# A change to a kernel

A Trainium2 kernel in raw Bass. Each change is traced through the code before it is run; then its result is given, and at the end why.

## The inputs

From the reference program:

~~~python
kernel_name = 'mk_cond_resid_d4_seqx_r8_59fc8a'
~~~

The reference program's inputs, by name, type and shape:

~~~text
x: float32 [2, 512, 128]
cond_8: float32 [2, 8]
L0_cond_W_base: float32 [128, 128]
L0_cond_b_base: float32 [128]
L0_cond_As: float32 [8, 16, 128]
L0_cond_Bs: float32 [8, 128, 16]
L1_cond_skill_gate: float32 [8, 128, 512]
L1_cond_skill_up: float32 [8, 128, 512]
L1_cond_skill_down: float32 [8, 512, 128]
L1_cond_shared_gate: float32 [128, 512]
L1_cond_shared_up: float32 [128, 512]
L1_cond_shared_down: float32 [512, 128]
L2_cond_weight: float32 [8, 128, 128]
L2_cond_mask: float32 [128, 128]
L2_cond_bias: float32 [128]
L3_cond_weight: float32 [8, 128, 128]
L3_cond_mask: float32 [128, 128]
L3_cond_bias: float32 [128]
~~~

## The kernel

This version passes the check below. Lines that stand in the diff are not repeated here, as marked.

~~~python
from contextlib import ExitStack
import concourse.bass as bass
from concourse import mybir
ALU = mybir.AluOpType
ACT = mybir.ActivationFunctionType
AX_X = mybir.AxisListType.X
F32 = mybir.dt.float32
F32R = mybir.dt.float32r
BF16 = mybir.dt.bfloat16
U32 = mybir.dt.uint32
P = 128
LORA_SCALING = 32.0 / 16
def cond_resid_kernel(
    nc: bass.Bass,
    x: bass.AP,
    cond: bass.AP,
    w_base: bass.AP,
    b_base: bass.AP,
    lora_a: bass.AP,
    lora_b: bass.AP,
    skill_gate: bass.AP,
    skill_up: bass.AP,
    skill_down: bass.AP,
    shared_gate: bass.AP,
    shared_up: bass.AP,
    shared_down: bass.AP,
    w_l2: bass.AP,
    mask_l2: bass.AP,
    bias_l2: bass.AP,
    w_l3: bass.AP,
    mask_l3: bass.AP,
    bias_l3: bass.AP,
    out: bass.AP,
):
    B, T, D = x.shape
    E = cond.shape[1]
    R = lora_a.shape[1]
    I = skill_gate.shape[2]
    assert D == P and E * R == P and T == 4 * P and B == 2
    NT = T // P
    NC = I // P
    UNITS = [(b, k) for b in range(B) for k in range(3)]
    STEPS = len(UNITS) * NC
    HALF = STEPS // B
    GATES = 2
    UPS = 3
    GELUS = 3
# ... lines 48 to 53 stand in the diff
    with ctx:
        def sb(name, shape, dt=F32):
            return ctx.enter_context(nc.sbuf_tensor(name, shape, dt))
# ... lines 57 to 69 stand in the diff
        w0_hi = sb("w0_hi", [P, P], F32R)
        w0_lo = sb("w0_lo", [P, P], F32R)
        bias0 = sb("bias0", [P, 1])
        cond_col = sb("cond_col", [P, B])
        cond_row = sb("cond_row", [P, B, E])
        own_group = sb("own_group", [P, 1, E])
# ... lines 76 to 88 stand in the diff
        x1_lo = sb("x1_lo", [P, B, T], F32R)
        w_raw = sb("w_raw", [P, NSETS, 3, I])
# ... lines 91 to 96 stand in the diff
        mask_nat = sb("mask_nat", [P, 2, 1, P])
        wmask = sb("wmask", [P, 2, B, P])
        wres = sb("wres", [P, 2, B, P])
        a3T = sb("a3T", [P, B, P])
        w23 = sb("w23", [P, B, P])
        bias2_col = sb("bias2_col", [P, 1])
# ... lines 103 to 108 stand in the diff
            return ctx.enter_context(nc.psum_tensor(name, [P, T], F32))
        gate_ps = [bank(f"gate_ps{i}") for i in range(GATES)]
        up_ps = [bank(f"up_ps{i}") for i in range(UPS)]
# ... lines 112 to 119 stand in the diff
        fold_ps = misc_ps
        out_ps = [[acc_ps[0], misc_ps], [gate_ps[0], gate_ps[1]]]
        x_in = [sem(f"x_in{b}") for b in range(B)]
        condrow_in = sem("condrow_in")
        lora_a_in = sem("lora_a_in")
        lora_b_in = sem("lora_b_in")
        wbase_in = sem("wbase_in")
        bias0_in = sem("bias0_in")
        w_in = [[sem(f"w_in{s}_{m}") for m in range(3)] for s in range(NSETS)]
        gw_in = sem("gw_in")
        mask_in = sem("mask_in")
        bias2_in = sem("bias2_in")
        bias3_in = sem("bias3_in")
        out_done = sem("out_done")
        tiny_ready = sem("tiny_ready")
        ident_ready = sem("ident_ready")
        xT_ps_ready = sem("xT_ps_ready")
        xT_by_dve = sem("xT_by_dve")
        xT_by_act = sem("xT_by_act")
        bT_ps_ready = sem("bT_ps_ready")
        bT_w_ready = sem("bT_w_ready")
        w0_ps_ready = sem("w0_ps_ready")
        w0_ready = sem("w0_ready")
        xT_hi_ready = sem("xT_hi_ready")
        xT_lo_ready = sem("xT_lo_ready")
        w0_hi_ready = sem("w0_hi_ready")
        w0_lo_ready = sem("w0_lo_ready")
        x1_ps_ready = sem("x1_ps_ready")
        x1_hi_ready = sem("x1_hi_ready")
# ... lines 149 to 155 stand in the diff
        gate_ready = sem("gate_ready")
        up_ready = sem("up_ready")
        gelu_done = sem("gelu_done")
        h_ready = sem("h_ready")
        h_hi_ready = sem("h_hi_ready")
        h_lo_ready = sem("h_lo_ready")
        down_done = sem("down_done")
        select_step = sem("select_step")
        wsum_step = sem("wsum_step")
        wmask_ready = sem("wmask_ready")
        wres_ready = sem("wres_ready")
        a3_ps_ready = sem("a3_ps_ready")
        a3_ready = sem("a3_ready")
        w23_ps_ready = sem("w23_ps_ready")
        w23_ready = sem("w23_ready")
        bias23_ready = sem("bias23_ready")
# ... lines 172 to 181 stand in the diff
            return slice(half * n, (half + 1) * n)
# ... lines 183 to 195 stand in the diff
                         shared_down.rearrange("(c p) d -> p c d", p=P)).then_inc(w_in[0][2], 16)
            sp.dma_start(x_nat[:, 1], x_v[1]).then_inc(x_in[1], 16)
            def fetch_experts(b):
                for k in range(2):
                    e = sp.value_load(top_idx[0:1, b, k:k + 1], min_val=0, max_val=E - 1)
                    s = weight_set(b, k + 1)
                    sp.dma_start(w_raw[:, s, 0], skill_gate[bass.ds(e, 1)].rearrange("a h i -> (a h) i")) \
                        .then_inc(w_in[s][0], 16)
                    sp.dma_start(w_raw[:, s, 1], skill_up[bass.ds(e, 1)].rearrange("a h i -> (a h) i")) \
                        .then_inc(w_in[s][1], 16)
                    sp.dma_start(w_raw[:, s, 2].rearrange("p (c d) -> p c d", c=NC),
                                 skill_down[bass.ds(e, 1)].rearrange("a (c p) d -> p (a c) d", p=P)) \
                        .then_inc(w_in[s][2], 16)
            sp.wait_ge(topk_step, 2 * B + 1)
            fetch_experts(0)
            for layer, (w, m) in enumerate([(w_l2, mask_l2), (w_l3, mask_l3)]):
                sp.dma_start(mask_nat[:, layer, 0], m).then_inc(mask_in, 16)
                sp.dma_start(gw[:, layer], w.rearrange("g o t -> o g t")).then_inc(gw_in, 16)
            sp.dma_start(bias2_col[:], bias_l2.rearrange("(p a) -> p a", a=1)).then_inc(bias2_in, 16)
            sp.dma_start(bias3_row[:, 0], bias_l3.partition_broadcast(P)).then_inc(bias3_in, 16)
            fetch_experts(1)
            out_v = out.rearrange("b (p n) d -> b p n d", n=NT)
# ... lines 218 to 227 stand in the diff
        def _(pool):
            nc.gpsimd.memset(tiny[:], 0.0).then_inc(tiny_ready, 1)
            nc.gpsimd.memset(ident[:], 0.0).then_inc(ident_ready, 1)
            pool.wait_ge(ident_ready, 1)
            nc.gpsimd.affine_select(out=ident[:], in_=ident[:], compare_op=ALU.not_equal, fill=1.0, base=0,
                                    pattern=[[-1, P]], channel_multiplier=1).then_inc(ident_ready, 1)
            def split_lo(ws, m):
                pool.wait_ge(w_in[ws][m], 16)
                pool.wait_ge(w_hi_ready, 3 * ws + m + 1)
                nc.gpsimd.tensor_tensor(w_lo[:, ws, m], w_raw[:, ws, m], w_hi[:, ws, m].bitcast(F32),
                                        ALU.subtract).then_inc(w_lo_ready, 1)
            def x1_whole(b):
                pool.wait_ge(x1_hi_ready, x1_halves(b))
                pool.wait_ge(x1_lo_ready, x1_halves(b))
                nc.gpsimd.tensor_tensor(x1[:, b], x1_hi[:, b].bitcast(F32), x1_lo[:, b].bitcast(F32), ALU.add) \
                    .then_inc(x1_ready, 1)
            for m in range(3):
                split_lo(0, m)
            for s in range(STEPS):
                if s in SPLIT_AT:
                    split_lo(*SPLIT_AT[s])
                if s == ROW1_SPLIT + 1:
                    pool.wait_ge(w0_ready, 2)
                    pool.wait_ge(w0_hi_ready, 1)
                    nc.gpsimd.tensor_tensor(w0_lo[:], w0_eff[:, 1], w0_hi[:].bitcast(F32), ALU.subtract) \
                        .then_inc(w0_lo_ready, 1)
                if s == ROW1_AT:
                    x1_whole(0)
                if s == HALF + 1:
                    x1_whole(1)
                if s == MASK_AT:
                    pool.wait_ge(wmask_ready, 1)
                    pool.wait_ge(ident_ready, 2)
                    nc.gpsimd.tensor_tensor(wres[:].rearrange("p l b t -> p (l b) t"),
# ... lines 262 to 279 stand in the diff
            def x1_upper(b):
                act.wait_ge(bias0_in, 16)
                for half, bank in enumerate(x1_ps[b]):
                    ts = x1_columns(b, half)
                    act.wait_ge(x1_ps_ready, 2 * b + half + 1)
                    nc.scalar.activation(x1_hi[:, b, ts], bank[:, 0:ts.stop - ts.start], ACT.Identity,
                                         bias=bias0[:, 0:1]).then_inc(x1_hi_ready, 1)
            act.wait_ge(xT_ps_ready, 2)
            nc.scalar.activation(xT[:, T // 2:], xT_ps[0][1][:, T // 2:], ACT.Copy).then_inc(xT_by_act, 1)
            x1_upper(0)
            act.wait_ge(w_hi_ready, 2)
            w_split(0, 2)
# ... lines 292 to 297 stand in the diff
                if s >= 1:
                    h_upper(s - 1)
                if s < STEPS:
                    act.wait_ge(gate_ready, s + 1)
                    if s >= GELUS:
                        act.wait_ge(h_ready, s - GELUS + 1)
                    nc.scalar.activation(gelu_g[:, s % GELUS], gate_ps[s % GATES][:], ACT.Gelu_apprx_tanh) \
                        .then_inc(gelu_done, 1)
                if s in SPLIT_AT:
                    w_split(*SPLIT_AT[s])
# ... lines 308 to 313 stand in the diff
                    x1_upper(1)
                if s == FOLD_AT:
# ... lines 316 to 321 stand in the diff
            for b in range(B):
                nc.vector.max(top_val[:, b], cond_row[:, b]).then_inc(topk_step, 1)
            dve.wait_ge(ident_ready, 2)
# ... lines 325 to 332 stand in the diff
            for b in range(B):
                nc.vector.max_index(top_idx[:, b], top_val[:, b], cond_row[:, b]).then_inc(topk_step, 1)
# ... lines 335 to 342 stand in the diff
            dve.wait_ge(select_step, 3)
            dve.wait_ge(bT_ps_ready, 1)
            weight_lora(0)
# ... lines 346 to 352 stand in the diff
            def x1_lower(b):
                dve.wait_ge(bias0_in, 16)
                for half, bank in enumerate(x1_ps[b]):
                    ts = x1_columns(b, half)
                    dve.wait_ge(x1_hi_ready, 2 * b + half + 1)
                    nc.vector.scalar_tensor_tensor(x1_lo[:, b, ts], bank[:, 0:ts.stop - ts.start], bias0[:, 0:1],
# ... lines 359 to 377 stand in the diff
                    g, b = n // B, n % B
                    scalar = cond_row[:, b, g:g + 1]
                    dve.wait_ge(gw_in, 32)
                    if g == 0:
                        nc.vector.tensor_scalar(wsum_ps[:, :, b], gw[:, :, g], scalar, None, ALU.mult) \
                            .then_inc(wsum_step, 1)
                    else:
                        dve.wait_ge(wsum_step, n - B + 1)
                        nc.vector.scalar_tensor_tensor(wsum_ps[:, :, b], gw[:, :, g], scalar, wsum_ps[:, :, b],
                                                       ALU.mult, ALU.add).then_inc(wsum_step, 1)
            def h_product(s):
                b, k = UNITS[s // NC]
# ... lines 390 to 405 stand in the diff
                m = NT // 2
                dve.wait_ge(out_ps_ready, 2 * b + (half if b == 0 else TAIL_ORDER.index(half)) + 1)
                nc.vector.tensor_tensor(out_sb[:, b, half * m:(half + 1) * m],
                                        out_ps[b][half][:, 0:m * P].rearrange("p (n o) -> p n o", n=m),
# ... lines 410 to 431 stand in the diff
                if s == MASK_AT:
                    dve.wait_ge(mask_in, 32)
                    dve.wait_ge(wsum_step, B * E)
                    nc.vector.tensor_tensor(wmask[:], wsum_ps, mask_nat[:].to_broadcast([P, 2, B, P]), ALU.mult) \
                        .then_inc(wmask_ready, 1)
                if s == W23_AT:
                    dve.wait_ge(w23_ps_ready, 1)
                    nc.vector.tensor_copy(w23[:].rearrange("p b o -> p (b o)"), fold_ps[:, B * P:2 * B * P]) \
                        .then_inc(w23_ready, 1)
                    dve.wait_ge(bias3_in, 16)
                    nc.vector.tensor_tensor(bias23[:], fold_ps[:, 0:B * P].rearrange("p (b o) -> p b o", b=B),
                                            bias3_row[:].to_broadcast([P, B, P]), ALU.add).then_inc(bias23_ready, 1)
                if s == STEPS:
                    dve.wait_ge(bias23_ready, 1)
                    output(0, 0)
# ... lines 447 to 457 stand in the diff
        def _(pe):
            mm = nc.tensor.matmul
            def keep_busy(columns):
                for first in range(0, columns, P):
                    n = min(P, columns - first)
                    mm(busy_ps[:, 0:n], ones_bf16, ones_bf16[:, 0:n], start=True, stop=True)
            def transpose_x(b, ns):
                pe.wait_ge(x_in[b], 16)
                for n in ns:
                    last = nc.tensor.transpose(xT_ps[b][2 * n // NT][:, n * P:(n + 1) * P], x_nat[:, b, n], ident[:])
                last.then_inc(xT_ps_ready, 1)
            def layer0_base(b):
                pe.wait_ge(wbase_in, 16)
                mm(w0_ps[b][:, 0:P], wbase_sb[:], ident[:], start=True, stop=False)
            def layer0_lora(b):
                pe.wait_ge(bT_w_ready, b + 1)
                pe.wait_ge(lora_a_in, 16)
                mm(w0_ps[b][:, 0:P], a_sb[:], bT_w[:, b], start=False, stop=True).then_inc(w0_ps_ready, 1)
            def layer0_row0():
                pe.wait_ge(w0_ready, 1)
                for half, bank in enumerate(x1_ps[0]):
                    ts = x1_columns(0, half)
                    pe.wait_ge((xT_by_dve, xT_by_act)[half], 1)
                    mm(bank[:, 0:ts.stop - ts.start], w0_eff[:, 0], xT[:, ts], start=True, stop=True) \
                        .then_inc(x1_ps_ready, 1)
            def layer0_row1():
                bank = x1_ps[1][0]
                pe.wait_ge(xT_hi_ready, 1)
                pe.wait_ge(w0_hi_ready, 1)
                pe.wait_ge(w0_lo_ready, 1)
                pe.wait_ge(xT_lo_ready, 1)
                mm(bank[:], w0_hi[:], xT_hi[:], start=True, stop=False)
                mm(bank[:], w0_lo[:], xT_hi[:], start=False, stop=False)
                mm(bank[:], w0_hi[:], xT_lo[:], start=False, stop=True).then_inc(x1_ps_ready, 1)
# ... lines 492 to 499 stand in the diff
            layer0_lora(0)
            keep_busy(4 * P)
            layer0_row0()
            HI_HI, HI_LO, LO_HI = range(3)
            def product(s, m, part, start, stop):
                b, k = UNITS[s // NC]
                ws, c = weight_set(b, k), s % NC
                cols = slice(c * P, (c + 1) * P)
                ps = (gate_ps[s % GATES], up_ps[s % UPS])[m]
                if start:
                    if m == 0 and s >= GATES:
                        pe.wait_ge(gelu_done, s - GATES + 1)
                    if m == 1 and s >= UPS:
                        pe.wait_ge(h_lo_ready, s - UPS + 1)
                if part == HI_HI:
                    pe.wait_ge(w_hi_ready, 3 * ws + m + 1)
                    pe.wait_ge(x1_hi_ready, x1_halves(b))
                    last = mm(ps[:], w_hi[:, ws, m, cols], x1_hi[:, b], start=start, stop=stop)
                elif part == HI_LO:
                    pe.wait_ge(w_lo_ready, 3 * ws + m + 1)
                    last = mm(ps[:], w_lo[:, ws, m, cols], x1_hi[:, b], start=start, stop=stop)
                else:
                    pe.wait_ge(x1_lo_ready, x1_halves(b))
                    last = mm(ps[:], w_hi[:, ws, m, cols], x1_lo[:, b], start=start, stop=stop)
                if stop:
                    last.then_inc((gate_ready, up_ready)[m], 1)
            def down_upper(s):
                b, k = UNITS[s // NC]
# ... lines 528 to 552 stand in the diff
                pe.wait_ge(x1_hi_ready, half + 1)
                for s in range(GATES):
                    mm(gate_ps[s][:, ts], w_hi[:, 0, 0, s * P:(s + 1) * P], x1_hi[:, 0, ts],
                       start=half == 0, stop=False)
            for s in range(GATES):
                product(s, 1, HI_HI, True, False)
            for s in range(GATES):
                product(s, 0, LO_HI, False, False)
                product(s, 0, HI_LO, False, True)
            for s in range(GATES):
                product(s, 1, LO_HI, False, False)
            for s in range(GATES):
                product(s, 1, HI_LO, False, True)
            for s in range(GATES, STEPS + LAG):
                if s < STEPS:
                    for m in range(2):
                        product(s, m, HI_HI, True, False)
                        product(s, m, HI_LO, False, False)
                        product(s, m, LO_HI, False, True)
                if s == ROW1_IN:
                    layer0_base(1)
                    layer0_lora(1)
                    transpose_x(1, range(NT))
                if s == ROW1_AT:
                    layer0_row1()
                if s == FOLD_AT:
                    pe.wait_ge(wres_ready, 1)
                    for b in range(B):
                        last = nc.tensor.transpose(fold_ps[:, b * P:(b + 1) * P], wres[:, 1, b], ident[:])
                    last.then_inc(a3_ps_ready, 1)
                if s == W23_AT:
                    pe.wait_ge(a3_ready, 1)
                    pe.wait_ge(bias2_in, 16)
                    for b in range(B):
                        mm(fold_ps[:, (B + b) * P:(B + b + 1) * P], wres[:, 0, b], a3T[:, b], start=True, stop=True)
                    mm(fold_ps[:, 0:B * P], bias2_col[:].to_broadcast([P, P]), a3T[:].rearrange("p b t -> p (b t)"),
                       start=True, stop=True).then_inc(w23_ps_ready, 1)
                if s == OUT0_AT:
                    pe.wait_ge(x2_ready, 1)
                    pe.wait_ge(w23_ready, 1)
                    output(0, 0)
                down_upper(s - LAG)
                down_lower(s - LAG)
            pe.wait_ge(bias23_ready, 1)
            output(0, 1)
            for half in TAIL_ORDER:
                output(1, half)
_INS = ["x", "cond_8", "L0_cond_W_base", "L0_cond_b_base", "L0_cond_As", "L0_cond_Bs",
        "L1_cond_skill_gate", "L1_cond_skill_up", "L1_cond_skill_down",
        "L1_cond_shared_gate", "L1_cond_shared_up", "L1_cond_shared_down",
        "L2_cond_weight", "L2_cond_mask", "L2_cond_bias", "L3_cond_weight", "L3_cond_mask", "L3_cond_bias"]
def kernel(**inputs):
    import numpy as np
    import concourse.bacc as bacc
    from concourse.bass_utils import run_bass_kernel_spmd
    nc = bacc.Bacc("TRN2", target_bir_lowering=False, num_devices=1)
    arrays, args = {}, []
    for name in _INS:
        a = np.ascontiguousarray(inputs[name])
        arrays[f"in_{name}"] = a
        args.append(nc.dram_tensor(f"in_{name}", a.shape, mybir.dt.from_np(a.dtype), kind="ExternalInput").ap())
    args.append(nc.dram_tensor("out", inputs["x"].shape, F32, kind="ExternalOutput").ap())
    cond_resid_kernel(nc, *args)
    r = run_bass_kernel_spmd(nc, [arrays], core_ids=[0])
    return r.results[0]["out"]
~~~

## The check

Each version is built for the chip and then run in the instruction-level simulator with its race detector on. The run must end, and the outputs must be finite and agree with the reference within bounds. A version can fail by a data race, a semaphore race, a deadlock, NaN or inf, wrong values, a read of memory that it has not written, or a refusal by the build. The simulator fills memory that was never written with NaN and refuses most reads of bytes that still belong to an earlier tile.

## Change 1, to the kernel above

~~~diff
--- before.py
+++ after.py
@@ -48,6 +48,7 @@
     H_SLOTS = 4
     LAG = 2
     NSETS = 1 + 2 * B
+    BL = 4
     def weight_set(b, k):
         return 0 if k == 0 else 2 * b + k
     ctx = ExitStack()
@@ -57,13 +58,13 @@
         def sem(name):
             return ctx.enter_context(nc.semaphore(name))
         ident = sb("ident", [P, P])
-        tiny = sb("tiny", [P, 3])
+        tiny = sb("tiny", [P, 2])
         x_nat = sb("x_nat", [P, B, NT, D])
         xT = sb("xT", [P, T])
         xT_hi = sb("xT_hi", [P, T], F32R)
         xT_lo = sb("xT_lo", [P, T], F32R)
         a_sb = sb("a_sb", [P, D])
-        b_nat = sb("b_nat", [P, E, R])
+        b_nat = sb("b_nat", [P // BL, E, BL * R])
         wbase_sb = sb("wbase_sb", [P, D])
         bT_w = sb("bT_w", [P, B, P])
         w0_eff = sb("w0_eff", [P, B, P])
@@ -76,13 +77,8 @@
         cond_own = sb("cond_own", [P, B, E])
         top_val = sb("top_val", [P, B, 8])
         top_idx = sb("top_idx", [P, B, 8], U32)
-        top_dif = sb("top_dif", [P, B, 8])
-        top_exp = sb("top_exp", [P, B, 8])
-        z_sum = sb("z_sum", [P, B, 1])
-        z_inv = sb("z_inv", [P, B, 1])
-        probs = sb("probs", [P, B, 2])
-        pair_sum = sb("pair_sum", [P, B, 1])
-        pair_inv = sb("pair_inv", [P, B, 1])
+        top_dif = sb("top_dif", [P, B, 1])
+        top_tanh = sb("top_tanh", [P, B, 1])
         route_w = sb("route_w", [P, B, 2])
         x1 = sb("x1", [P, B, T])
         x1_hi = sb("x1_hi", [P, B, T], F32R)
@@ -91,6 +87,7 @@
         w_hi = sb("w_hi", [P, NSETS, 3, I], F32R)
         w_lo = sb("w_lo", [P, NSETS, 3, I], F32R)
         gelu_g = sb("gelu_g", [P, GELUS, T])
+        h_last = sb("h_last", [P, T])
         h_hi = sb("h_hi", [P, H_SLOTS, T], F32R)
         h_lo = sb("h_lo", [P, H_SLOTS, T], F32R)
         gw = sb("gw", [P, 2, E, P])
@@ -103,6 +100,7 @@
         bias3_row = sb("bias3_row", [P, 1, P])
         bias23 = sb("bias23", [P, B, P])
         x2T = sb("x2T", [P, B, T])
+        out_raw = sb("out_raw", [P, NT // 2, D])
         out_sb = sb("out_sb", [P, B, NT, D])
         ones_bf16 = nc.const_aps.tensor(1.0, (P, P), BF16)
         def bank(name):
@@ -112,8 +110,8 @@
         acc_ps = [bank(f"acc_ps{b}") for b in range(B)]
         misc_ps = bank("misc_ps")
         busy_ps = acc_ps[1]
-        bT_ps = gate_ps[1]
-        xT_ps = [[gate_ps[0], misc_ps], [acc_ps[1], acc_ps[1]]]
+        bT_ps = misc_ps
+        xT_ps = [[gate_ps[0], gate_ps[1]], [acc_ps[1], acc_ps[1]]]
         w0_ps = [up_ps[0], misc_ps]
         x1_ps = [[up_ps[2], acc_ps[0]], [acc_ps[1]]]
         wsum_ps = misc_ps[:].rearrange("p (l b t) -> p l b t", l=2, b=B)
@@ -149,7 +147,7 @@
         x1_lo_ready = sem("x1_lo_ready")
         x1_ready = sem("x1_ready")
         topk_step = sem("topk_step")
-        top_exp_ready = sem("top_exp_ready")
+        top_tanh_ready = sem("top_tanh_ready")
         route_step = sem("route_step")
         w_hi_ready = sem("w_hi_ready")
         w_lo_ready = sem("w_lo_ready")
@@ -172,10 +170,13 @@
         x2_ready = sem("x2_ready")
         out_ps_ready = sem("out_ps_ready")
         out_ready = sem("out_ready")
+        out_raw_ready = sem("out_raw_ready")
+        out01_ready = sem("out01_ready")
+        out01_done = sem("out01_done")
         SPLIT_AT = {1 + 3 * n + m: (ws, m) for n, ws in enumerate(range(1, NSETS)) for m in range(3)}
-        ROW1_IN, ROW1_SPLIT, ROW1_AT = 2, 3, 6
-        SUMS_AT = {s: 2 if s in (9, 10, 11, 12) else 1 for s in range(5, 17)}
-        MASK_AT, FOLD_AT, W23_AT, OUT0_AT = 17, 19, 21, 23
+        ROW1_IN, ROW1_SPLIT, ROW1_AT = 2, 3, 7
+        SUMS_AT = {s: 2 if s in (7, 9, 11, 13) else 1 for s in range(4, 16)}
+        MASK_AT, X2_AT, FOLD_AT, W23_AT, OUT0_AT = 16, 18, 19, 21, 23
         LAST = STEPS - 1
         def x1_columns(b, half):
             n = T // len(x1_ps[b])
@@ -183,13 +184,15 @@
         def x1_halves(b):
             return sum(len(x1_ps[r]) for r in range(b + 1))
         TAIL_ORDER = (1, 0)
+        HALVES = [slice(0, T // 2), slice(T // 2, T)]
         BUSY_AT_START = 24 * P
         block = ctx.enter_context(nc.Block())
         @block.sync
         def _(sp):
             x_v = x.rearrange("b (p n) d -> b p n d", n=NT)
-            sp.dma_start(b_nat[:], lora_b.rearrange("e o r -> o e r")).then_inc(lora_b_in, 16)
+            sp.dma_start(b_nat[:], lora_b.rearrange("e (q l) r -> q e (l r)", l=BL)).then_inc(lora_b_in, 16)
             sp.dma_start(x_nat[:, 0], x_v[0]).then_inc(x_in[0], 16)
+            sp.dma_start(a_sb[:], lora_a.rearrange("e r c -> (e r) c")).then_inc(lora_a_in, 16)
             sp.dma_start(w_raw[:, 0, 0], shared_gate).then_inc(w_in[0][0], 16)
             sp.dma_start(w_raw[:, 0, 1], shared_up).then_inc(w_in[0][1], 16)
             sp.dma_start(w_raw[:, 0, 2].rearrange("p (c d) -> p c d", c=NC),
@@ -218,10 +221,9 @@
             first, second = slice(0, NT // 2), slice(NT // 2, NT)
             sp.wait_ge(out_ready, 1)
             sp.dma_start(out_v[0][:, first], out_sb[:, 0, first]).then_inc(out_done, 16)
+            sp.wait_ge(out_ready, 2)
+            sp.dma_start(out_v[1][:, second], out_sb[:, 1, second]).then_inc(out_done, 16)
             sp.wait_ge(out_ready, 3)
-            sp.dma_start(out.rearrange("b (p n) d -> p b n d", n=NT)[:, :, second], out_sb[:, :, second]) \
-                .then_inc(out_done, 16)
-            sp.wait_ge(out_ready, 4)
             sp.dma_start(out_v[1][:, first], out_sb[:, 1, first]).then_inc(out_done, 16)
             sp.wait_ge(out_done, 3 * 16)
         @block.gpsimd
@@ -262,18 +264,20 @@
                                             wmask[:].rearrange("p l b t -> p (l b) t"),
                                             ident[:].rearrange("p (a t) -> p a t", a=1).to_broadcast([P, 2 * B, P]),
                                             ALU.add).then_inc(wres_ready, 1)
+            pool.wait_ge(bias23_ready, 1)
+            pool.wait_ge(out_raw_ready, 1)
+            nc.gpsimd.tensor_tensor(out_sb[:, 0, NT // 2:], out_raw[:], bias23[:, 0:1].to_broadcast([P, NT // 2, P]),
+                                    ALU.add).then_inc(out01_ready, 1)
         @block.scalar
         def _(act):
             act.dma_start(cond_row[:].rearrange("p b e -> p (b e)"),
                           cond.rearrange("b e -> (b e)").partition_broadcast(P)).then_inc(condrow_in, 16)
             act.dma_start(wbase_sb[:], w_base).then_inc(wbase_in, 16)
-            act.dma_start(a_sb[:], lora_a.rearrange("e r c -> (e r) c")).then_inc(lora_a_in, 16)
             act.dma_start(bias0[:], b_base.rearrange("(p a) -> p a", a=1)).then_inc(bias0_in, 16)
             act.wait_ge(tiny_ready, 1)
-            nc.scalar.activation(tiny[:, 1:2], tiny[:, 0:1], ACT.Exp)
+            nc.scalar.activation(tiny[:, 1:2], tiny[:, 0:1], ACT.Gelu_apprx_tanh)
             act.wait_ge(topk_step, B + 1)
-            nc.scalar.activation(top_exp[:], top_dif[:], ACT.Exp).then_inc(top_exp_ready, 1)
-            nc.scalar.activation(tiny[:, 2:3], tiny[:, 0:1], ACT.Gelu_apprx_tanh)
+            nc.scalar.activation(top_tanh[:], top_dif[:], ACT.Tanh, scale=0.5).then_inc(top_tanh_ready, 1)
             def w_split(s, m):
                 act.wait_ge(w_in[s][m], 16)
                 nc.scalar.activation(w_hi[:, s, m], w_raw[:, s, m], ACT.Copy).then_inc(w_hi_ready, 1)
@@ -292,6 +296,11 @@
             def h_upper(s):
                 if s >= H_SLOTS:
                     act.wait_ge(down_done, s - H_SLOTS + 1)
+                if s == LAST:
+                    for half, ts in enumerate(HALVES):
+                        act.wait_ge(h_ready, s + half + 1)
+                        nc.scalar.activation(h_hi[:, s % H_SLOTS, ts], h_last[:, ts], ACT.Copy).then_inc(h_hi_ready, 1)
+                    return
                 act.wait_ge(h_ready, s + 1)
                 nc.scalar.activation(h_hi[:, s % H_SLOTS], up_ps[s % UPS][:], ACT.Copy).then_inc(h_hi_ready, 1)
             for s in range(STEPS + 1):
@@ -308,6 +317,7 @@
                 if s == ROW1_SPLIT:
                     act.wait_ge(xT_ps_ready, 3)
                     nc.scalar.activation(xT_hi[:], xT_ps[1][0][:], ACT.Copy).then_inc(xT_hi_ready, 1)
+                if s == ROW1_SPLIT + 1:
                     act.wait_ge(w0_ready, 2)
                     nc.scalar.activation(w0_hi[:], w0_eff[:, 1], ACT.Copy).then_inc(w0_hi_ready, 1)
                 if s == ROW1_AT + 1:
@@ -316,6 +326,13 @@
                     act.wait_ge(a3_ps_ready, 1)
                     nc.scalar.activation(a3T[:].rearrange("p b t -> p (b t)"), fold_ps[:, 0:B * P], ACT.Copy) \
                         .then_inc(a3_ready, 1)
+            act.wait_ge(out_ps_ready, 2)
+            nc.scalar.activation(out_raw[:].rearrange("p n o -> p (n o)"), out_ps[0][1][:, 0:T // 2], ACT.Copy) \
+                .then_inc(out_raw_ready, 1)
+            act.wait_ge(out01_ready, 1)
+            act.dma_start(out.rearrange("b (p n) d -> b p n d", n=NT)[0][:, NT // 2:], out_sb[:, 0, NT // 2:]) \
+                .then_inc(out01_done, 16)
+            act.wait_ge(out01_done, 16)
         @block.vector
         def _(dve):
             dve.wait_ge(condrow_in, 16)
@@ -325,8 +342,8 @@
             nc.vector.reduce_sum(own_group[:], ident[:].rearrange("p (a g o) -> p a g o", a=1, o=R), AX_X) \
                 .then_inc(select_step, 1)
             dve.wait_ge(topk_step, B)
-            nc.vector.tensor_tensor(top_dif[:], top_val[:], top_val[:, :, 0:1].to_broadcast([P, B, 8]),
-                                    ALU.subtract).then_inc(topk_step, 1)
+            nc.vector.tensor_tensor(top_dif[:], top_val[:, :, 1:2], top_val[:, :, 0:1], ALU.subtract) \
+                .then_inc(topk_step, 1)
             dve.wait_ge(select_step, 1)
             nc.vector.tensor_tensor(cond_own[:], cond_row[:], own_group[:].to_broadcast([P, B, E]), ALU.mult) \
                 .then_inc(select_step, 1)
@@ -335,8 +352,10 @@
             dve.wait_ge(select_step, 2)
             nc.vector.reduce_sum(cond_col[:], cond_own[:], AX_X).then_inc(select_step, 1)
             def weight_lora(b):
-                nc.vector.tensor_scalar(bT_w[:, b], bT_ps[:, 0:P], cond_col[:, b:b + 1], LORA_SCALING,
-                                        ALU.mult, ALU.mult).then_inc(bT_w_ready, 1)
+                nc.vector.tensor_scalar(bT_w[:, b].rearrange("p (q l) -> p l q", l=BL),
+                                        bT_ps[:, 0:P].rearrange("p (l q) -> p l q", l=BL),
+                                        cond_col[:, b:b + 1], LORA_SCALING, ALU.mult, ALU.mult) \
+                    .then_inc(bT_w_ready, 1)
             def layer0_weight(b):
                 dve.wait_ge(w0_ps_ready, b + 1)
                 nc.vector.tensor_tensor(w0_eff[:, b], w0_ps[b][:, 0:P], ident[:], ALU.add).then_inc(w0_ready, 1)
@@ -346,7 +365,6 @@
             dve.wait_ge(xT_ps_ready, 1)
             nc.vector.tensor_copy(xT[:, 0:T // 2], xT_ps[0][0][:, 0:T // 2]).then_inc(xT_by_dve, 1)
             layer0_weight(0)
-            weight_lora(1)
             for m in range(2):
                 dve.wait_ge(w_in[0][m], 16)
                 nc.vector.tensor_copy(w_hi[:, 0, m], w_raw[:, 0, m]).then_inc(w_hi_ready, 1)
@@ -359,19 +377,12 @@
                                                    x1_hi[:, b, ts].bitcast(F32), ALU.add, ALU.subtract) \
                         .then_inc(x1_lo_ready, 1)
             x1_lower(0)
+            weight_lora(1)
             def routing_weights():
-                done = [0]
-                def route(instruction):
-                    done[0] += 1
-                    instruction.then_inc(route_step, 1)
-                    dve.wait_ge(route_step, done[0])
-                dve.wait_ge(top_exp_ready, 1)
-                route(nc.vector.reduce_sum(z_sum[:], top_exp[:], AX_X))
-                route(nc.vector.reciprocal(z_inv[:], z_sum[:]))
-                route(nc.vector.tensor_tensor(probs[:], top_exp[:, :, 0:2], z_inv[:].to_broadcast([P, B, 2]), ALU.mult))
-                route(nc.vector.reduce_sum(pair_sum[:], probs[:], AX_X))
-                route(nc.vector.reciprocal(pair_inv[:], pair_sum[:]))
-                route(nc.vector.tensor_tensor(route_w[:], probs[:], pair_inv[:].to_broadcast([P, B, 2]), ALU.mult))
+                dve.wait_ge(top_tanh_ready, 1)
+                for k, sign in enumerate((-0.5, 0.5)):
+                    nc.vector.tensor_scalar(route_w[:, :, k:k + 1], top_tanh[:], sign, 0.5, ALU.mult, ALU.add) \
+                        .then_inc(route_step, 1)
             assert sum(SUMS_AT.values()) == B * E
             def group_sums(first, count):
                 for n in range(first, first + count):
@@ -390,16 +401,30 @@
                 up = up_ps[s % UPS]
                 dve.wait_ge(up_ready, s + 1)
                 dve.wait_ge(gelu_done, s + 1)
-                if k == 0:
+                if k == 1:
+                    dve.wait_ge(route_step, 2)
+                if s == LAST:
+                    for ts in HALVES:
+                        nc.vector.scalar_tensor_tensor(h_last[:, ts], up[:, ts], route_w[:, b, k - 1:k],
+                                                       gelu_g[:, s % GELUS, ts], ALU.mult, ALU.mult).then_inc(h_ready, 1)
+                elif k == 0:
                     nc.vector.tensor_tensor(up[:], up[:], gelu_g[:, s % GELUS], ALU.mult).then_inc(h_ready, 1)
                 else:
                     nc.vector.scalar_tensor_tensor(up[:], up[:], route_w[:, b, k - 1:k], gelu_g[:, s % GELUS],
                                                    ALU.mult, ALU.mult).then_inc(h_ready, 1)
             def h_lower(s):
+                if s >= H_SLOTS:
+                    dve.wait_ge(down_done, s - H_SLOTS + 1)
+                if s == LAST:
+                    for half, ts in enumerate(HALVES):
+                        dve.wait_ge(h_ready, s + half + 1)
+                        dve.wait_ge(h_hi_ready, s + half + 1)
+                        nc.vector.tensor_tensor(h_lo[:, s % H_SLOTS, ts], h_last[:, ts],
+                                                h_hi[:, s % H_SLOTS, ts].bitcast(F32), ALU.subtract) \
+                            .then_inc(h_lo_ready, 1)
+                    return
                 dve.wait_ge(h_ready, s + 1)
                 dve.wait_ge(h_hi_ready, s + 1)
-                if s >= H_SLOTS:
-                    dve.wait_ge(down_done, s - H_SLOTS + 1)
                 nc.vector.tensor_tensor(h_lo[:, s % H_SLOTS], up_ps[s % UPS][:],
                                         h_hi[:, s % H_SLOTS].bitcast(F32), ALU.subtract).then_inc(h_lo_ready, 1)
             def output(b, half):
@@ -410,22 +435,23 @@
                                         bias23[:, b:b + 1].to_broadcast([P, m, P]), ALU.add).then_inc(out_ready, 1)
             routing_weights()
             for s in range(STEPS + 1):
-                if s == ROW1_SPLIT:
-                    dve.wait_ge(bT_w_ready, 2)
-                    layer0_weight(1)
-                    dve.wait_ge(xT_ps_ready, 3)
-                    dve.wait_ge(xT_hi_ready, 1)
-                    nc.vector.tensor_tensor(xT_lo[:], xT_ps[1][0][:], xT_hi[:].bitcast(F32), ALU.subtract) \
-                        .then_inc(xT_lo_ready, 1)
                 if s in SUMS_AT:
                     group_sums(sum(n for t, n in SUMS_AT.items() if t < s), SUMS_AT[s])
                 if s >= 1:
                     h_lower(s - 1)
                 if s < STEPS:
                     h_product(s)
+                if s == ROW1_SPLIT:
+                    dve.wait_ge(bT_w_ready, 2)
+                    layer0_weight(1)
+                if s == ROW1_SPLIT + 1:
+                    dve.wait_ge(xT_ps_ready, 3)
+                    dve.wait_ge(xT_hi_ready, 1)
+                    nc.vector.tensor_tensor(xT_lo[:], xT_ps[1][0][:], xT_hi[:].bitcast(F32), ALU.subtract) \
+                        .then_inc(xT_lo_ready, 1)
                 if s == ROW1_AT + 1:
                     x1_lower(1)
-                if s == HALF + LAG:
+                if s == X2_AT:
                     dve.wait_ge(down_done, HALF)
                     dve.wait_ge(x1_ready, 1)
                     nc.vector.tensor_tensor(x2T[:, 0], acc_ps[0][:], x1[:, 0], ALU.add).then_inc(x2_ready, 1)
@@ -447,11 +473,8 @@
             dve.wait_ge(down_done, STEPS)
             dve.wait_ge(x1_ready, 2)
             for half in TAIL_ORDER:
-                for n in range(half * NT // 2, (half + 1) * NT // 2):
-                    ts = slice(n * P, (n + 1) * P)
-                    nc.vector.tensor_tensor(x2T[:, 1, ts], acc_ps[1][:, ts], x1[:, 1, ts], ALU.add) \
-                        .then_inc(x2_ready, 1)
-            output(0, 1)
+                ts = HALVES[half]
+                nc.vector.tensor_tensor(x2T[:, 1, ts], acc_ps[1][:, ts], x1[:, 1, ts], ALU.add).then_inc(x2_ready, 1)
             for half in TAIL_ORDER:
                 output(1, half)
         @block.tensor
@@ -492,8 +515,11 @@
             keep_busy(BUSY_AT_START)
             pe.wait_ge(ident_ready, 2)
             pe.wait_ge(lora_b_in, 16)
-            nc.tensor.transpose(bT_ps[:, 0:P], b_nat[:].rearrange("p e r -> p (e r)"), ident[:]) \
-                .then_inc(bT_ps_ready, 1)
+            Q = P // BL
+            for l in range(BL):
+                last = nc.tensor.transpose(bT_ps[:, l * Q:(l + 1) * Q], b_nat[:, :, l * R:(l + 1) * R],
+                                           ident[0:Q, 0:Q])
+            last.then_inc(bT_ps_ready, 1)
             transpose_x(0, range(0, NT // 2))
             transpose_x(0, range(NT // 2, NT))
             layer0_base(0)
@@ -528,25 +554,24 @@
                 ws, c, i = weight_set(b, k), s % NC, s % H_SLOTS
                 cols = slice(c * P, (c + 1) * P)
                 pe.wait_ge(w_lo_ready, 3 * ws + 3)
-                pe.wait_ge(h_hi_ready, s + 1)
+                pe.wait_ge(h_hi_ready, s + (len(HALVES) if s == LAST else 1))
                 mm(acc_ps[b][:], w_hi[:, ws, 2, cols], h_hi[:, i], start=s % HALF == 0, stop=False)
                 mm(acc_ps[b][:], w_lo[:, ws, 2, cols], h_hi[:, i], start=False, stop=False)
             def down_lower(s):
                 b, k = UNITS[s // NC]
                 ws, c, i = weight_set(b, k), s % NC, s % H_SLOTS
                 cols = slice(c * P, (c + 1) * P)
-                pe.wait_ge(h_lo_ready, s + 1)
+                pe.wait_ge(h_lo_ready, s + (len(HALVES) if s == LAST else 1))
                 mm(acc_ps[b][:], w_hi[:, ws, 2, cols], h_lo[:, i], start=False, stop=s % HALF == HALF - 1) \
                     .then_inc(down_done, 1)
             def output(b, half):
+                if b == 1:
+                    pe.wait_ge(x2_ready, 2 + TAIL_ORDER.index(half))
                 for j in range(NT // 2):
-                    if b == 1:
-                        pe.wait_ge(x2_ready, 2 + TAIL_ORDER.index(half) * NT // 2 + j)
                     n = half * NT // 2 + j
                     last = mm(out_ps[b][half][:, j * P:(j + 1) * P], x2T[:, b, n * P:(n + 1) * P], w23[:, b],
                               start=True, stop=True)
                 last.then_inc(out_ps_ready, 1)
-            pe.wait_ge(bT_w_ready, 2)
             pe.wait_ge(w_hi_ready, 1)
             for half in range(2):
                 ts = x1_columns(0, half)
~~~

### Trace

1. Hunks in diff order.
- `BL = 4`; `tiny` narrows to [P,2]; `b_nat` becomes [32, E, 4R].
- `top_exp`, `probs`, the sums and their inverses go; `top_dif` [P,B,1] remains and `top_tanh` [P,B,1] is new. New `h_last`, `out_raw`.
- `bT_ps` moves from `gate_ps[1]` to `misc_ps`; `xT_ps[0][1]` moves from `misc_ps` to `gate_ps[1]`.
- Semaphores `top_tanh_ready`, `out_raw_ready`, `out01_ready`, `out01_done` appear. ROW1_AT 7, sums at 4..15, MASK_AT 16, X2_AT 18.
- SP: new `lora_b` layout, `a_sb` load, output stores reordered. Pool and ACT take over output (0,1).
- ACT: Tanh, halved last `h_upper`, `w0_hi` one step later.
- DVE: `weight_lora` permuted, `weight_lora(1)` moved after `x1_lower(0)`, new routing, halved last step, row-1 work moved, x2 in halves.
- PE: four small transposes, new `h_hi_ready`/`h_lo_ready` counts, x2 wait per half, and `pe.wait_ge(bT_w_ready, 2)` removed.

2. Constants. OUT0_AT = 23 and weight splits at 1..15 fit NC = 4, STEPS = 24, HALF = 12, LAST = 23. The sums total 12 + 4 = 16, which is B*E with E = 8, R = 16.

3. LoRA permutation. `b_nat[q,e,l*R+r]` is `lora_b[e,4q+l,r]`. Transpose l puts row (e r), column q at `bT_ps[:, l*32+q]`. `weight_lora` reads "p (l q) -> p l q" and writes "p (q l) -> p l q", so column 4q+l receives output 4q+l. Values are right. The transpose input is a [32,8,16] view; the free dimension is 128 elements, and the Trainium skill's dim-0 partition rule is kept. The skill does not say whether the builder wants a 2-D view here.

4. Routing. With d = v1 - v0, the renormalised top-two softmax gives 0.5 - 0.5 tanh(d/2) and 0.5 + 0.5 tanh(d/2). The signs (-0.5, 0.5) match. `route_step` reaches 2, and `h_product` waits for 2 in every k = 1 unit before reading; k = 2 follows on the same queue.

5. `xT_ps[0][1]` in `gate_ps[1]`. ACT copies it with `xT_by_act`, and `layer0_row0` waits for that on half 1. The later `mm(gate_ps[s][:, ts] ...)` on PE comes after that wait. That overwrite is ordered.

6. `bT_ps` in `misc_ps`. Who next writes those bytes? `w0_ps = [up_ps[0], misc_ps]`, so `layer0_base(1)` at s = ROW1_IN = 2 executes `mm(w0_ps[b][:, 0:P], wbase_sb[:], ident[:], start=True, stop=False)` on columns 0..127 of misc, exactly the columns both `weight_lora` calls read. Its only own wait is `pe.wait_ge(wbase_in, 16)`. `bT_w_ready >= 2` stands in `layer0_lora(1)`, issued after that matmul.

7. Does an earlier PE wait cover the read by `weight_lora(1)`? That read now follows `x1_lower(0)` on DVE. PE waits up to the end of the s = 2 products, apart from those on loads and on `ident_ready`:
- `bT_w_ready >= 1` in `layer0_lora(0)`: covers only `weight_lora(0)`.
- `w0_ready >= 1`, `xT_by_dve`, `xT_by_act`: all earlier on DVE, or on ACT.
- `w_hi_ready` up to 2: DVE copies before `x1_lower(0)`.
- `w_lo_ready` up to 2: Pool, which waits only for those copies and loads.
- `x1_hi_ready >= 2`: ACT.
- `x1_lo_ready >= 2`: `x1_lower(0)`, the instruction just before `weight_lora(1)`. It says nothing of its successor's completion.
- `gelu_done >= 1` for product(2,0): ACT's gelu(0), which waits for `gate_ready` and precedes `h_upper(0)`, so it has no `h_ready` behind it.
- m = 1 at s = 2 has s < UPS, so no `h_lo_ready` wait. `down_upper(0)`, with `h_hi_ready`, is issued after the ROW1_IN block.

8. Could another route close it? `h_ready >= 1` would imply that `weight_lora(1)` was issued first on DVE, but no PE wait before `layer0_base(1)` depends on it. The removed `pe.wait_ge(bT_w_ready, 2)` stood before the gate matmuls and would have ordered this read. So DVE's read of misc and PE's write of the same bank, same columns, have no ordering. The Trainium skill's PSUM page adds that a TensorE write and a VectorE read on one bank and quadrant at once collide, and that the hardware does not arbitrate. In time, a run of matmuls sits between, so the values may well come out right; an ordering is still missing.

9. Remaining misc uses. `layer0_weight(1)` at s = 3 reads misc after `w0_ps_ready >= 2`; `group_sums` first writes at s = 4, later on DVE. FOLD waits for `wres_ready`, which follows `wmask`. `output(0,1)` waits for `bias23_ready`. These hold.

10. Row 1. ACT `xT_hi` at 3 needs PE's s = 2 transposes; DVE forms `w0_eff` at 3 and `xT_lo` at 4; ACT and Pool split `w0` at 4; PE uses everything at 7, and x1 row 1 is first needed at 12. No cycle appears.

11. Last step. `h_ready`, `h_hi_ready` and `h_lo_ready` each go to 24 and 25; readers wait for s+half+1 and PE for s+2 = 25. The h slot is guarded by `down_done >= 20` on both ACT and DVE. Counts agree.

12. Tail. `out_ps_ready` goes 1 (0,0), 2 (0,1), 3 (1,1), 4 (1,0). ACT waits for 2, DVE for 1, 3, 4. `out_ready` reaches 3 and SP stores second then first in that order. Pool waits for `bias23_ready` and `out_raw_ready`, touches SBUF only, and ACT stores after `out01_ready`. `x2_ready` is 1, then 2 and 3, as PE waits. X2 at 18 needs `down_done` 12, reached at PE s = 13. All close.

13. Weighing. One fault stands: the unordered read of `bT_ps` by `weight_lora(1)` against `layer0_base(1)` in `misc_ps`, early in the run. No deadlock or wrong count competes with it. The forecast is a data race reported by the detector; the doubt left is whether the usual spacing hides it.

Verdict before the run: it fails with a data race (chance of passing: 17 in 100).

### Result

The version was refused by the build.

~~~text
AssertionError: matmul: the stationary operand (lhsT) lowers to [[512, 32], [64, 8], [1, 16]], which must be a [K, M] pattern with exactly one free dimension (got 3 dims including the partition dim); slice or rearrange lhsT so its free dims merge (the compiler back end: "RHS AP can only have one free dimension")
  line 640, in kernel: cond_resid_kernel(nc, *args)
  line 480, in cond_resid_kernel: @block.tensor
  line 520, in _: last = nc.tensor.transpose(bT_ps[:, l * Q:(l + 1) * Q], b_nat[:, :, l * R:(l + 1) * R],
~~~

## Trying a fix

The build rejects `b_nat[:, :, l * R:(l + 1) * R]` as `lhsT`. Its lowered pattern is [[512, 32], [64, 8], [1, 16]]: 32 partitions, eight groups 64 elements apart, and 16 contiguous elements in each. Sixteen is not the group step, so the two free dimensions cannot merge. The change to `[P // BL, E, BL * R]`, sliced inside each group, set this off. The stationary operand needs all (e r) values of one l in a single row. A Pool copy into an l-major tile supplies that and keeps the new load of 64-element runs; a DMA directly into l-major order would shorten its runs to 16. PE must wait for that copy. Separately, steps 6 to 8 hold: `layer0_base(1)` can overwrite `misc_ps` under `weight_lora(1)`, so `bT_w_ready` must reach B before it.

~~~diff
--- before.py
+++ after.py
@@ -66,4 +66,5 @@
         a_sb = sb("a_sb", [P, D])
         b_nat = sb("b_nat", [P // BL, E, BL * R])
+        b_by_l = sb("b_by_l", [P // BL, BL, E * R])
         wbase_sb = sb("wbase_sb", [P, D])
         bT_w = sb("bT_w", [P, B, P])
@@ -174,4 +175,5 @@
         out01_ready = sem("out01_ready")
         out01_done = sem("out01_done")
+        b_by_l_ready = sem("b_by_l_ready")
         SPLIT_AT = {1 + 3 * n + m: (ws, m) for n, ws in enumerate(range(1, NSETS)) for m in range(3)}
         ROW1_IN, ROW1_SPLIT, ROW1_AT = 2, 3, 7
@@ -234,4 +236,7 @@
             nc.gpsimd.affine_select(out=ident[:], in_=ident[:], compare_op=ALU.not_equal, fill=1.0, base=0,
                                     pattern=[[-1, P]], channel_multiplier=1).then_inc(ident_ready, 1)
+            pool.wait_ge(lora_b_in, 16)
+            nc.gpsimd.tensor_copy(b_by_l[:].rearrange("q l (e r) -> q l e r", e=E),
+                                  b_nat[:].rearrange("q e (l r) -> q l e r", l=BL)).then_inc(b_by_l_ready, 1)
             def split_lo(ws, m):
                 pool.wait_ge(w_in[ws][m], 16)
@@ -515,9 +520,8 @@
             keep_busy(BUSY_AT_START)
             pe.wait_ge(ident_ready, 2)
-            pe.wait_ge(lora_b_in, 16)
+            pe.wait_ge(b_by_l_ready, 1)
             Q = P // BL
             for l in range(BL):
-                last = nc.tensor.transpose(bT_ps[:, l * Q:(l + 1) * Q], b_nat[:, :, l * R:(l + 1) * R],
-                                           ident[0:Q, 0:Q])
+                last = nc.tensor.transpose(bT_ps[:, l * Q:(l + 1) * Q], b_by_l[:, l], ident[0:Q, 0:Q])
             last.then_inc(bT_ps_ready, 1)
             transpose_x(0, range(0, NT // 2))
@@ -596,4 +600,5 @@
                         product(s, m, LO_HI, False, True)
                 if s == ROW1_IN:
+                    pe.wait_ge(bT_w_ready, B)
                     layer0_base(1)
                     layer0_lora(1)
~~~

Each `b_by_l[:, l]` is 128 contiguous elements, and its order (e r) leaves the permutation in `weight_lora` valid. The copy adds 2 KiB per partition, one semaphore and a four-dimensional view. The wait for B closes the `misc_ps` overwrite without a cycle, because `weight_lora(1)` needs no step-2 result. The remaining risk is another build limit or an ordering that the refusal hid; a pass is more likely. Chance of passing: 85 in 100.

The patched version failed with a data race.

~~~text
RaceCondition: Single-core race (core 0)
WRITE(misc_ps) without proper synchronization with prior op READ(misc_ps) which is DVE instruction #26, but this WRITE is only synchronized with DVE instructions through #23.
Prior Instruction I-461 : DVE TensorTensor wait:S[w0_ps_ready]>=2 out=[dt.float32@w0_eff_set+128:[[256, 128], [1, 128]]] in=[dt.float32@misc_ps_set:[[512, 128], [1, 128]], dt.float32@ident_set:[[128, 128], [1, 128]]] op=AluOpType.add  update:S[w0_ready]++1
[cut]
~~~

### A second try, on top of the first

The first try's build and `bT_ps` faults are gone; a race they hid now shows. The prior operation, I-461, is `layer0_weight(1)` reading `misc_ps`. Counting the printed Vector instructions makes it #26, and makes `h_product(2)` #23. `h_lower(2)`, reached at s = 3, waits for `h_ready` 3, the last completion observed. The writer's entry is cut off, but it is likely #27, the first `group_sums` write to `wsum_ps` at s = 4, which waits only for `gw_in`. Change 1 set this off by starting `SUMS_AT` at 4 and moving `layer0_weight(1)` behind `h_product(3)`. Queue order does not show the read complete. A repair must supply that completion: `w0_ready` reaches 2 with #26. Waiting in `group_sums` keeps the new schedule. The other moved or new Vector operations show no such gap.

~~~diff
--- before.py
+++ after.py
@@ -395,4 +395,5 @@
                     scalar = cond_row[:, b, g:g + 1]
                     dve.wait_ge(gw_in, 32)
+                    dve.wait_ge(w0_ready, 2)
                     if g == 0:
                         nc.vector.tensor_scalar(wsum_ps[:, :, b], gw[:, :, g], scalar, None, ALU.mult) \
~~~

The new wait names the completion of instruction #26 before any sum writes `misc_ps`. Its increment comes from an instruction already ahead in the same queue, whose PE input is produced at step 2, so no cycle arises. No count or space changes. A later fault in the split last step or tail could still be hidden, but their counts agree, so a pass is likely. Chance of passing: 90 in 100.

The patched version passed the check.

The pass confirms that the patches together satisfy the check; the patched version was not run on a chip. They cure both reported faults for the check, but no run tested the `bT_w_ready` wait alone. The price is a Pool copy in front of the PE transposes, and `layer0_base(1)` no longer overlaps `weight_lora(1)`. That wait could stand inside `layer0_base` as a wait for `b + 1`, but not for B: the latter would hold `layer0_base(0)`, on which `x1_lower(0)` and so `weight_lora(1)` depend, and deadlock. The sums could instead start once a later `h_ready` wait covers `layer0_weight(1)`.

## Why change 1 failed

A PE transpose takes its data as the stationary operand, per the Trainium skill's TensorE page; by the build's message that operand may have one free dim. Before the change `[P, E, R]` made `(e r)` contiguous, so it merged.

The second rule is the detector's: between two Vector instructions like these, queue order alone does not complete an earlier read. Formerly the sums began at s = 5, behind a wait for `h_product(3)`, which then followed `layer0_weight(1)`.

On a chip. The build refuses this version, so no program exists and nothing reaches a chip.

The trace in hindsight. Step 3 had the right operand and let it go: "The transpose input is a [32,8,16] view; the free dimension is 128 elements". It counted the elements, never formed the strides, and left open whether a 2-D view is needed. The removed line's rearrange to `p (e r)`, missing from the new call, was the visible hint.

Step 9 met the second fault and passed it: it took "later on DVE" as enough between the read by `layer0_weight(1)` and the first sum. It had to ask which completion the Vector engine had waited for by then. Step 13's "One fault stands" was therefore wrong twice over.

Step 2 is also wrong on one count: `SPLIT_AT` has 4 sets of 3 matrices, so its keys run 1 to 12, not 1 to 15. Nothing rests on it.

The race of steps 6 to 8 was never run by itself: the build failed first, and the first try already held its wait. On the printed waits the reasoning stands.

To carry over. When a change re-lays a buffer whose slice feeds a transpose or matmul as stationary operand, write the slice's [step, count] pairs and check that the free dims merge into one. An element count of 128 does not show it. When it also moves a read or a write of a shared bank, find the wait that shows the read complete, even if both are on one engine.
